# A change to a kernel

A Trainium2 kernel in Tile for eight cores. Each change is traced through the code before it is run; then its result is given, and at the end why.

## The inputs

From the reference program:

~~~python
kernel_name = 'mk_adaln_d1_jaxref_r8_21106e'
~~~

The reference program's inputs, by name, type and shape, before any split over the cores:

~~~text
L0_attn_x: bfloat16 [8, 256, 128]
L0_attn_Wq: bfloat16 [8, 128, 128]
L0_attn_bq: bfloat16 [8, 128]
L0_attn_Wk: bfloat16 [8, 128, 128]
L0_attn_bk: bfloat16 [8, 128]
L0_attn_Wv: bfloat16 [8, 128, 128]
L0_attn_bv: bfloat16 [8, 128]
L0_attn_Wo: bfloat16 [8, 128, 128]
L0_attn_bo: bfloat16 [8, 128]
L0_attn_ln1_s: bfloat16 [8, 128]
L0_attn_ln1_b: bfloat16 [8, 128]
L0_attn_Wf1: bfloat16 [8, 128, 512]
L0_attn_bf1: bfloat16 [8, 512]
L0_attn_Wf2: bfloat16 [8, 512, 128]
L0_attn_bf2: bfloat16 [8, 128]
L0_attn_ln2_s: bfloat16 [8, 128]
L0_attn_ln2_b: bfloat16 [8, 128]
L0_ffn_router_w: bfloat16 [128, 8]
L0_ffn_gate_w: bfloat16 [8, 128, 128]
L0_ffn_up_w: bfloat16 [8, 128, 128]
L0_ffn_down_w: bfloat16 [8, 128, 128]
L0_ffn_shared_gate_w: bfloat16 [128, 256]
L0_ffn_shared_up_w: bfloat16 [128, 256]
L0_ffn_shared_down_w: bfloat16 [256, 128]
L0_c: bfloat16 [8, 128]
L0_wmod: bfloat16 [128, 768]
~~~

## The kernel

This version passes the check below.

~~~python
from concourse import mybir
import concourse.bass as bass
A = mybir.AluOpType
F = mybir.ActivationFunctionType
F32 = mybir.dt.float32
BF = mybir.dt.bfloat16
FR = mybir.dt.float32r
F16 = mybir.dt.float16
NB = 8
def input_shard_spec():
    s = ("core_a", "core_b", "hbm")
    return {"L0_attn_x": (s, None, None), "L0_c": (s, None)}
def kernel(tc, ins, outs):
    nc = tc.nc
    out = outs[0]
    I = {k.replace("L0_attn_", "").replace("L0_ffn_", "").replace("L0_", ""): v for k, v in ins.items()}
    xin = ins["L0_attn_x"]
    V, S, P, T = nc.vector, nc.scalar, nc.gpsimd, nc.tensor
    E_ = mybir.EngineType
    order = tc.manual_schedule(engines={E_.PE, E_.Activation, E_.DVE, E_.Pool, E_.SP})
    with tc.sbuf_pool(name="w", bufs=1) as wp, tc.sbuf_pool(name="t", bufs=2) as tp, tc.psum_pool(name="ps", bufs=1) as pp:
        def sb(shape, dt, name):
            return wp.tile(shape, dt, name=name)
        order.__enter__()
        x_tm = sb([128, 2, 128], BF, "x_tm")
        nc.sync.dma_start(out=x_tm[:], in_=xin[0].rearrange("(p t) f -> p t f", t=2))
        ccol = sb([128, 1], BF, "ccol")
        nc.scalar.dma_start(out=ccol[:], in_=I["c"][:, :].rearrange("o f -> f o"))
        zz = sb([128, 512], BF, "zz")
        V.memset(zz[:], 0.0)
        lnt = sb([128, 128], BF, "lnt")
        V.memset(lnt[:], 0.0)
        lnq = sb([128, 128], BF, "lnq")
        V.memset(lnq[:], 0.0)
        wmod = sb([128, 768], BF, "wmod")
        nc.sync.dma_start(out=wmod[:], in_=I["wmod"][:, :])
        first = sb([128, 4, 128], BF, "first")
        for j, n in enumerate(("Wk", "Wq", "Wv", "Wo")):
            nc.sync.dma_start(out=first[:, j, :], in_=I[n][0])
        S.preload_act_table_set("exp_and_others")
        for j, n in enumerate(("bk", "bq", "bv")):
            nc.scalar.dma_start(out=lnq[32 * j:32 * j + 8, :], in_=I[n][:, :])
        ident = sb([128, 128], BF, "ident")
        P.memset(ident[:], 0.0)
        P.affine_select(out=ident[:], in_=ident[:], compare_op=A.not_equal, fill=1.0, base=0,
                        pattern=[[-1, 128]], channel_multiplier=1)
        BT = sb([128, 768], BF, "BT")
        V.memset(BT[:], 0.0)
        onm = sb([128, 128], BF, "onm")
        V.memset(onm[:], 1.0 / 128)
        onm32 = sb([128, 128], F32, "onm32")
        V.memset(onm32[:], 1.0 / 128)
        onmr = sb([128, 128], FR, "onmr")
        V.tensor_copy(onmr[:], onm[:])
        mhalf = sb([128, 1], F32, "mhalf")
        V.memset(mhalf[:], -0.5)
        epsz = sb([128, 1], F32, "epsz")
        V.memset(epsz[:], 1e-6)
        cen = sb([128, 128], BF, "cen")
        V.tensor_scalar(cen[:], ident[:], 1.0 / 128, None, A.subtract)
        id32 = sb([128, 128], F32, "id32")
        V.tensor_copy(id32[:], ident[:])
        cenr = sb([128, 128], FR, "cenr")
        V.tensor_copy(cenr[:], cen[:])
        cen32 = sb([128, 128], F32, "cen32")
        V.tensor_copy(cen32[:], cen[:])
        W = {}
        for n in ("Wk", "Wq", "Wv", "Wo"):
            W[n] = sb([128, NB, 128], F32, n)
        W["Wf1"] = sb([128, NB, 512], FR, "Wf1")
        W["Wf2"] = sb([128, NB, 4, 128], FR, "Wf2")
        first1 = sb([128, 512], BF, "first1")
        first2 = sb([128, 512], BF, "first2")
        nc.sync.dma_start(out=first1[:], in_=I["Wf1"][0])
        nc.sync.dma_start(out=first2[:].rearrange("p (j d) -> p j d", j=4), in_=I["Wf2"][0].rearrange("(p j) d -> p j d", j=4))
        boff = {"bf1": 256, "bo": 0, "bf2": 128}
        for n, o in boff.items():
            w = 512 if n == "bf1" else 128
            nc.sync.dma_start(out=BT[0:8, o:o + w], in_=I[n][:, :])
        Wb = sb([128, 3, NB, 128], BF, "Wb")
        for j, n in enumerate(("Wk", "Wq", "Wv")):
            nc.sync.dma_start(out=Wb[:, j], in_=I[n].rearrange("b d a -> d b a"))
        def load_block(n, lo, hi):
            if n == "Wf1":
                P.dma_start(out=W[n][:, lo:hi, :], in_=I[n][lo:hi].rearrange("b d a -> d b a"))
            elif n == "Wf2":
                P.dma_start(out=W[n][:, lo:hi], in_=I[n][lo:hi].rearrange("b (p j) d -> p b j d", j=4))
            else:
                P.dma_start(out=W[n][:, lo:hi, :], in_=I[n][lo:hi].rearrange("b d a -> d b a"))
        psK = pp.tile([128, 512], F32, name="psK")
        psQV = pp.tile([128, 512], F32, name="psQV")
        psF = [pp.tile([128, 512], F32, name=f"psF{h}") for h in range(2)]
        psO = [pp.tile([128, 512], F32, name=f"psO{h}") for h in range(2)]
        psL = [pp.tile([128, 512], F32, name=f"psL{h}") for h in range(2)]
        def hs(h):
            return slice(128 * h, 128 * h + 128)
        def bc(col, n):
            return col.to_broadcast([128, n])
        def mm(o, l, r, st, sp):
            T.matmul(o, l, r, start=st, stop=sp)
        def warm(bank, n):
            for _ in range(n):
                mm(bank[:], zz[:, 0:128], zz[:], True, True)
        warm(psK, 3)
        def set_eps(e):
            for h in range(2):
                V.memset(psL[h][:, 128:129], float((128 * e) ** 0.5))
        set_eps(1e-6)
        xT = sb([128, 256], BF, "xT")
        xT32 = sb([128, 256], F32, "xT32")
        st6 = sb([128, 2, 6], F32, "st6")
        mv = sb([128, 2, 2], F32, "mv")
        for h in range(2):
            mm(psO[h][:, 0:128], x_tm[:, h, :], ident[:], True, True)
        warm(psK, 2)
        for h in range(2):
            V.bn_stats(st6[:, h, :], x_tm[:, h, :])
        for h in range(2):
            V.bn_aggr(mv[:, h, :], st6[:, h, :])
        ve = sb([128, 2], F32, "ve")
        V.tensor_scalar(ve[:], mv[:, :, 1], 1e-5, None, A.add)
        r0 = sb([128, 2], F32, "r0")
        P.tensor_tensor(r0[:], ve[:], mhalf[:].to_broadcast([128, 2]), A.pow)
        for j, n in enumerate(("ln1_s", "ln1_b", "ln2_s", "ln2_b")):
            P.dma_start(out=lnt[8 * j:8 * j + 8, :], in_=I[n][:, :])
        for n in ("Wk", "Wq", "Wv", "Wo", "Wf1", "Wf2"):
            load_block(n, 1, 2)
        th = sb([128, 1], F32, "th")
        S.activation(th[:], ccol[:], F.Tanh, scale=0.5)
        for j, n in enumerate(("Wk", "Wq")):
            S.copy(W[n][:, 0, :], first[:, j, :])
        for h in range(2):
            V.tensor_copy(xT[:, hs(h)], psO[h][:, 0:128])
            mm(psF[h][:, 0:128], onm[:], xT[:, hs(h)], True, True)
        sc0 = sb([128, 1], F32, "sc0")
        V.scalar_tensor_tensor(sc0[:], th[:], 1.0, ccol[:], A.add, A.mult)
        scl = sb([128, 1], BF, "scl")
        V.tensor_scalar(scl[:], sc0[:], 0.5, None, A.mult)
        for j in range(6):
            mm(psQV[:, j:j + 1], wmod[:, 128 * j:128 * j + 128], scl[:], True, True)
        warm(psK, 1)
        for h in range(2):
            mm(psL[h][:, 384:512], bc(r0[:, h:h + 1], 128), id32[:], True, True)
        V.tensor_copy(xT32[:], xT[:])
        cs0 = sb([128, 256], F32, "cs0")
        for h in range(2):
            V.scalar_tensor_tensor(cs0[:, hs(h)], psF[h][:, 0:128], -1.0, xT32[:, hs(h)], A.mult, A.add)
        mod = sb([128, 6], F32, "mod")
        V.tensor_copy(mod[:], psQV[:, 0:6])
        onep = sb([128, 6], F32, "onep")
        V.tensor_scalar(onep[:], mod[:], 1.0, None, A.add)
        modb = sb([128, 6], BF, "modb")
        V.tensor_copy(modb[:], mod[:])
        bprev, bprevf = modb[:, 0:1], sb([128, 1], F32, "bprevf")
        V.tensor_copy(bprevf[:], bprev)
        bprevf = bprevf[:]
        xs = tp.tile([128, 256], F32, name="xs")
        for h in range(2):
            V.scalar_tensor_tensor(xs[:, hs(h)], cs0[:, hs(h)], onep[:, 1:2], psL[h][:, 384:512], A.mult, A.mult)
        S.preload_act_table_set("natural_log_exp_and_others")
        for n in range(3):
            mm(psO[1][:, 256 + n:257 + n], first[:, n, :], bprev, n == 0, n == 2)
        mm(psF[0][:, 256:384], lnq[:], ident[:, :], True, True)
        def project(i, x):
            for h in range(2):
                mm(psK[:, hs(h)], W["Wk"][:, i, :], x[:, hs(h)], True, True)
                mm(psQV[:, hs(h)], W["Wq"][:, i, :], x[:, hs(h)], True, True)
        project(0, xs)
        colq = sb([128, 3, 8], F32, "colq")
        V.tensor_copy(colq[:], psF[0][:, 256:352].rearrange("p (n i) -> p n i", n=3)[:, :, 0:8])
        colf = sb([128, 64], F32, "colf")
        bqa = sb([128, 3, 8], F32, "bqa")
        bq1a = sb([128, 3, 8], F32, "bq1a")
        nka = sb([128, 8], F32, "nka")
        def make_bias(src, sl):
            V.tensor_tensor(bqa[:, :, sl], src, colq[:, :, sl], A.add)
            V.tensor_scalar(nka[:, sl], bqa[:, 0, sl], -1.0, None, A.mult)
            V.tensor_scalar(bq1a[:, :, sl], bqa[:, :, sl], 1.0, None, A.add)
        def more_bias():
            make_bias(psO[1][:, 256:280].rearrange("p (n i) -> p n i", n=3)[:, :, 0:7], slice(1, 8))
        make_bias(psO[1][:, 256:259].unsqueeze(2), slice(0, 1))
        for j, n in ((2, "Wv"), (3, "Wo")):
            V.tensor_copy(W[n][:, 0, :], first[:, j, :])
        colb = sb([128, 64], BF, "colb")
        b1rs = sb([128, NB, 2], FR, "b1rs")
        def gates():
            mag = sb([128, 6], F32, "mag")
            V.scalar_tensor_tensor(mag[:], mod[:], -1.0, mod[:], A.mult, A.max)
            V.tensor_scalar(mag[:], mag[:], 0.25, None, A.max)
            sgn = sb([128, 6], F32, "sgn")
            V.tensor_scalar(sgn[:], mod[:], 0.0, 2.0, A.is_ge, A.mult)
            gate = sb([128, 6], F32, "gate")
            V.scalar_tensor_tensor(gate[:], sgn[:], -1.0, mag[:], A.add, A.mult)
            gab = sb([128, 6], BF, "gab")
            V.tensor_copy(gab[:], gate[:])
            sla = sb([128, 1], F32, "sla")
            V.tensor_tensor(sla[:], colf[:, 23:24], gate[:, 2:3], A.mult)
            bla = sb([128, 1], BF, "bla")
            V.tensor_tensor(bla[:], colf[:, 31:32], gate[:, 2:3], A.mult)
            blaf = sb([128, 1], F32, "blaf")
            V.tensor_copy(blaf[:], bla[:])
            return gab, sla, bla, blaf
        rw = sb([128, 8], BF, "rw")
        gw = sb([128, 10, 128], BF, "gw")
        uw = sb([128, 10, 128], BF, "uw")
        dw = sb([128, 10, 128], BF, "dw")
        dws = sb([128, 10, 128], BF, "dws")
        gbB = sb([128, 128], BF, "gbB")
        tri = sb([128, 8, 8], F32, "tri")
        late = []
        for n in ("Wk", "Wq", "Wv", "Wo", "Wf1", "Wf2"):
            late.append(lambda n=n: load_block(n, 2, 4))
        for n in ("Wk", "Wq", "Wv", "Wo", "Wf1", "Wf2"):
            late.append(lambda n=n: load_block(n, 4, 8))
        late.append(lambda: P.dma_start(out=rw[:], in_=I["router_w"][:, :]))
        late.append(lambda: P.dma_start(out=dw[:, 0:8, :], in_=I["down_w"].rearrange("e h f -> h e f")))
        late.append(lambda: P.dma_start(out=dw[:, 8:10, :], in_=I["shared_down_w"].rearrange("(e f) h -> f e h", e=2)))
        for t, n in ((gw, "gate"), (uw, "up")):
            late.append(lambda t=t, n=n: P.dma_start(out=t[:, 0:8, :], in_=I[n + "_w"].rearrange("e h f -> h e f")))
            late.append(lambda t=t, n=n: P.dma_start(out=t[:, 8:10, :], in_=I["shared_" + n + "_w"].rearrange("h (e f) -> h e f", e=2)))
        def load_more(k):
            for _ in range(k):
                if late:
                    late.pop(0)()
        tmv = [psL[h][:, 0:128] for h in range(2)]
        rbv = [psL[h][:, 384:512] for h in range(2)]
        mb1 = [psK[:, 256:384], psQV[:, 0:128]]
        mb2 = [psF[h][:, 0:128] for h in range(2)]
        fv = [psK[:, 0:128], psQV[:, 0:128]]
        pf = [[psF[0], psF[1]], [psO[0], psO[1]]]
        def ln_square(h):
            junk = tp.tile([128, 129], BF, name=f"junk{h}")
            var = tp.tile([128, 1], F32, name=f"var{h}")
            S.activation(junk[:], psL[h][:, 0:129], F.Square, scale=float(128 ** -0.5), accum_out=var[:])
            r = tp.tile([128, 1], F32, name=f"r{h}")
            P.tensor_tensor(r[:], var[:], mhalf[:], A.pow)
            return r
        def ln_center(h, x, bcol, g, mb):
            y = tp.tile([128, 128], F32, name=f"y{h}")
            V.scalar_tensor_tensor(y[:], x[:, hs(h)], bcol, g[:, hs(h)], A.add, A.add)
            cs = tp.tile([128, 128], F32, name=f"cs{h}")
            V.scalar_tensor_tensor(cs[:], mb[h], -1.0, y[:], A.mult, A.add)
            return cs
        def gelu_ln(src, x, bcol, mb, xr=None, brow=None):
            gr = tp.tile([128, 256], FR, name="gr")
            g = tp.tile([128, 256], F32, name="g")
            cs, r = [None, None], [None, None]
            for h in range(2):
                S.activation(gr[:, hs(h)], src[h], F.Gelu_apprx_tanh)
                if xr is not None:
                    mm(tmv[h], bc(brow, 128), cen[:], True, False)
                    mm(tmv[h], xr[:, hs(h)], cenr[:], False, False)
                mm(tmv[h], gr[:, hs(h)], cenr[:], False, True)
            S.activation(g[:, hs(0)], src[0], F.Gelu_apprx_tanh)
            r[0] = ln_square(0)
            S.activation(g[:, hs(1)], src[1], F.Gelu_apprx_tanh)
            r[1] = ln_square(1)
            for h in range(2):
                if xr is not None:
                    mm(mb[h], onm[:], bc(brow, 128), True, False)
                    mm(mb[h], onmr[:], xr[:, hs(h)], False, False)
                mm(mb[h], onmr[:], gr[:, hs(h)], False, True)
                cs[h] = ln_center(h, x, bcol, g, mb)
            return cs, r
        def spread(h, r):
            mm(rbv[h], bc(r[h][:], 128), id32[:], True, True)
        for i in range(NB):
            last = i == NB - 1
            sel = bc(ident[:, i:i + 1], 128)
            wk, wq, wv, wo = (W[n][:, i, :] for n in ("Wk", "Wq", "Wv", "Wo"))
            w1 = W["Wf1"][:, i, :].rearrange("d (f j) -> d j f", j=4)
            def ffn_bias(h):
                for j in range(4):
                    o = pf[h][j // 2][:, 128 * (j % 2):128 * (j % 2) + 128]
                    mm(o, BT[:, 256:768].rearrange("p (f j) -> p j f", j=4)[:, j, :], sel, j % 2 == 0, False)
                    mm(o.rearrange("p (a b) -> p a b", b=2), w1[:, j, :], b1rs[:, i, :].unsqueeze(1).to_broadcast([128, 64, 2]), False, False)
            mm(psO[0][:, 0:256], wv, xs[:], True, True)
            mk = tp.tile([128, 256], F32, name="mk")
            S.activation(mk[:], psK[:, 0:256], F.Relu, scale=-1.0, bias=nka[:, i:i + 1])
            ek = tp.tile([128, 256], F32, name="ek")
            S.activation(ek[:], mk[:], F.Exp, scale=-1.0)
            mq = tp.tile([128, 256], F32, name="mq")
            V.tensor_scalar(mq[:], psQV[:, 0:256], bqa[:, 1, i:i + 1], 0.0, A.add, A.min)
            eq = tp.tile([128, 256], F32, name="eq")
            S.activation(eq[:], mq[:], F.Exp)
            if i == 0:
                S.copy(W["Wf1"][:, 0, :], first1[:])
            xq = tp.tile([128, 256], F32, name="xq")
            V.tensor_scalar(xq[:], psQV[:, 0:256], bq1a[:, 1, i:i + 1], 1.0, A.add, A.max)
            K = tp.tile([128, 256], F32, name="K")
            ks = tp.tile([128, 1], F32, name="ks")
            V.scalar_tensor_tensor(K[:], psK[:, 0:256], bq1a[:, 0, i:i + 1], ek[:], A.add, A.max, accum_out=ks[:])
            Q = tp.tile([128, 256], F32, name="Q")
            V.scalar_tensor_tensor(Q[:], eq[:], -1.0, xq[:], A.add, A.add)
            lz = tp.tile([128, 256], F32, name="lz")
            S.activation(lz[:], Q[:], F.Ln, scale=ks[:], bias=epsz[:])
            z = tp.tile([128, 256], F32, name="z")
            S.activation(z[:], lz[:], F.Exp, scale=-1.0)
            S.preload_act_table(F.Gelu_apprx_tanh)
            kvj = tp.tile([128, 256], F32, name="kvj")
            kv0 = tp.tile([128, 1], F32, name="kv0")
            V.tensor_tensor_reduce(out=kvj[:], in0=K[:], in1=psO[0][:, 0:256], op0=A.mult, op1=A.add,
                                   scale=1.0, scalar=0.0, accum_out=kv0[:])
            kv = tp.tile([128, 1], F32, name="kv")
            V.scalar_tensor_tensor(kv[:], ks[:], bqa[:, 2, i:i + 1], kv0[:], A.mult, A.add)
            if i == 0:
                mm(psL[0][:, 256:320], lnt[:], ident[:, 0:64], True, True)
                V.tensor_copy(colf[:, 0:32], psL[0][:, 256:288])
                V.tensor_copy(b1rs[:], colf[:, 8:16].unsqueeze(2).to_broadcast([128, NB, 2]))
                V.tensor_copy(colb[:, 0:32], colf[:, 0:32])
            b1, b1f = colb[:, 8 + i:9 + i], colf[:, 8 + i:9 + i]
            warm(psO[1], 2)
            for h in range(2):
                mm(tmv[h], bc(bprev, 128), cen[:], True, False)
                mm(tmv[h], xs[:, hs(h)], cen32[:], False, False)
            ffn_bias(0)
            for h in range(2):
                mm(mb1[h], onm[:], bc(bprev, 128), True, False)
            for h in range(2):
                mm(psO[h][:, 0:128], BT[:, 0:128], sel, True, False)
            mm(mb1[0], onm32[:], xs[:, hs(0)], False, False)
            vv = tp.tile([128, 256], F32, name="vv")
            for h in range(2):
                V.scalar_tensor_tensor(vv[:, hs(h)], Q[:, hs(h)], kv[:], z[:, hs(h)], A.mult, A.mult)
                mm(psO[h][:, 0:128], wo, vv[:, hs(h)], False, True)
            mm(mb1[1], onm32[:], xs[:, hs(1)], False, False)
            if i == 0:
                V.tensor_copy(W["Wf2"][:, 0].rearrange("p j d -> p (j d)"), first2[:])
            cs, r = gelu_ln([psO[h][:, 0:128] for h in range(2)], xs, bprevf, mb1)
            ffn_bias(1)
            x1 = tp.tile([128, 256], F32, name="x1")
            x1r = tp.tile([128, 256], FR, name="x1r")
            for h in range(2):
                spread(h, r)
                V.scalar_tensor_tensor(x1r[:, hs(h)], cs[h][:], colf[:, i:i + 1], rbv[h], A.mult, A.mult)
            for h in range(2):
                V.scalar_tensor_tensor(x1[:, hs(h)], cs[h][:], colf[:, i:i + 1], rbv[h], A.mult, A.mult)
            load_more(3)
            for h in range(2):
                mm(fv[h], BT[:, 128:256], sel, True, False)
            hh = tp.tile([128, 2, 512], FR, name="hh")
            for h in range(2):
                for j in range(4):
                    mm(pf[h][j // 2][:, 128 * (j % 2):128 * (j % 2) + 128], w1[:, j, :], x1r[:, hs(h)], False, j % 2 == 1)
                for q in range(2):
                    S.activation(hh[:, h, 256 * q:256 * q + 256], pf[h][q][:, 0:256], F.Gelu_apprx_tanh)
            for h in range(2):
                for j in range(4):
                    mm(fv[h], W["Wf2"][:, i, j, :], hh[:, h, 128 * j:128 * j + 128], False, j == 3)
            if i == 0:
                gab, sla, bla, blaf = gates()
                P.memset(tri[:], 1.0)
                P.affine_select(out=tri[:], in_=tri[:], compare_op=A.is_gt, fill=0.0, base=0,
                                pattern=[[1, 8], [-1, 8]], channel_multiplier=0)
            if i == 1:
                mm(psO[1][:, 256:384], bc(gab[:, 5:6], 128), ident[:], True, True)
                V.tensor_copy(gbB[:], psO[1][:, 256:384])
            if last:
                for h in range(2):
                    V.memset(psO[h][:, 128:129], float((128 * 1e-5) ** 0.5))
                    mm(psO[h][:, 0:128], bc(bla[:], 128), cen[:], True, False)
                    mm(psO[h][:, 0:128], xT[:, hs(h)], cen[:], False, False)
            if 3 <= i:
                k2 = 2 * (i - 3)
                V.tensor_tensor(dws[:, k2:k2 + 2, :], dw[:, k2:k2 + 2, :], gbB[:].unsqueeze(1).to_broadcast([128, 2, 128]), A.mult)
            cs, r = gelu_ln(fv, x1, b1f, mb2, x1r, b1)
            if last:
                S.preload_act_table(F.Silu)
            else:
                S.preload_act_table_set("natural_log_exp_and_others")
            xn = tp.tile([128, 256], F32, name="xs")
            bprev, bprevf = colb[:, 24 + i:25 + i], colf[:, 24 + i:25 + i]
            for h in range(2):
                spread(h, r)
                V.scalar_tensor_tensor(xn[:, hs(h)], cs[h][:], sla[:] if last else colf[:, 16 + i:17 + i], rbv[h], A.mult, A.mult)
            if not last:
                if i == 0:
                    for k in range(7):
                        for n in range(3):
                            mm(psO[1][:, 256 + 8 * n + k:257 + 8 * n + k], Wb[:, n, k + 1, :], colb[:, 24 + k:25 + k], k + n == 0, k + n == 8)
                    more_bias()
                else:
                    warm(psO[1], 1)
                project(i + 1, xn)
                load_more(3)
            xs = xn
        h2p = tp.tile([128, 256], F32, name="h2p")
        h2 = sb([128, 256], F16, "h2")
        lgx = sb([128, 2, 16], F32, "lgx")
        V.memset(lgx[:], -3.0e38)
        top = sb([128, 2, 8], F32, "top")
        V.memset(top[:], -3.0e38)
        cs, r = [], []
        m3 = [psF[h][:, 128:256] for h in range(2)]
        for h in range(2):
            mm(m3[h], onm[:], bc(bla[:], 128), True, False)
            mm(m3[h], onm[:], xT[:, hs(h)], False, False)
        for h in range(2):
            mm(psO[h][:, 0:128], xs[:, hs(h)], cen32[:], False, True)
        for h in range(2):
            junk = tp.tile([128, 129], BF, name=f"junk{h}")
            var = tp.tile([128, 1], F32, name=f"var{h}")
            S.activation(junk[:], psO[h][:, 0:129], F.Square, scale=float(128 ** -0.5), accum_out=var[:])
            t = tp.tile([128, 1], F32, name=f"r{h}")
            P.tensor_tensor(t[:], var[:], mhalf[:], A.pow)
            r.append(t)
            mm(m3[h], onm32[:], xs[:, hs(h)], False, True)
        acc = [psL[h][:, 0:128] for h in range(2)]
        for h in range(2):
            mm(acc[h], xT[:, hs(h)], ident[:], True, False)
            mm(acc[h], bc(bla[:], 128), ident[:], False, False)
        for h in range(2):
            y = tp.tile([128, 128], F32, name=f"y{h}")
            V.scalar_tensor_tensor(y[:], xs[:, hs(h)], blaf[:], xT32[:, hs(h)], A.add, A.add)
            c3 = tp.tile([128, 128], F32, name=f"cs{h}")
            V.scalar_tensor_tensor(c3[:], m3[h], -1.0, y[:], A.mult, A.add)
            cs.append(c3)
        for h in range(2):
            rb3 = psO[h][:, 384:512]
            mm(rb3, bc(r[h][:], 128), id32[:], True, True)
            V.scalar_tensor_tensor(h2p[:, hs(h)], cs[h][:], onep[:, 4:5], rb3, A.mult, A.mult)
        for h in range(2):
            V.tensor_scalar(h2[:, hs(h)], h2p[:, hs(h)], mod[:, 3:4], None, A.add)
        banks = [psF[0], psF[1], psK, psQV]
        seq = [8, 9, 0, 1, 2, 3, 4, 5, 6, 7]
        pool_e = (0, 2)
        sus, pend = {}, {}
        def gate_up(n):
            e, b = seq[n], banks[n % 4]
            mm(b[:, 0:256], gw[:, e, :], h2[:], True, True)
            mm(b[:, 256:512], uw[:, e, :], h2[:], True, True)
            sg = tp.tile([128, 256], BF, name="sg", bufs=5)
            S.activation(sg[:], b[:, 0:256], F.Silu)
            pend[n] = (sg, b)
        def product(n):
            sg, b = pend[n]
            su = tp.tile([128, 256], BF, name="su", bufs=10)
            V.tensor_tensor(su[:], sg[:], b[:, 256:512], A.mult)
            sus[n] = su
        def down(n):
            for h in range(2):
                mm(acc[h], sus[n][:, hs(h)], dws[:, seq[n], :], False, n == 9)
        for h in range(2):
            mm(psO[0][:, 256 + 8 * h:264 + 8 * h], h2[:, hs(h)], rw[:], h == 0, h == 1)
        V.tensor_copy(lgx[:, :, 0:8], psO[0][:, 256:272].rearrange("p (a b) -> p a b", a=2))
        m8 = sb([128, 2, 8], F32, "m8")
        for h in range(2):
            V.max(m8[:, h, :], lgx[:, h, 0:8])
        dl = sb([128, 2, 8], F32, "dl")
        V.tensor_tensor(dl[:], lgx[:, :, 0:8], m8[:, :, 0:1].to_broadcast([128, 2, 8]), A.subtract)
        V.tensor_copy(top[:, :, 0:2], m8[:, :, 0:2])
        gate_up(0)
        th2 = sb([128, 2, 8], F32, "th2")
        S.activation(th2[:], dl[:], F.Tanh, scale=0.5)
        for n in range(1, 4):
            gate_up(n)
        for h in range(2):
            mm(acc[h], xs[:, hs(h)], id32[:], False, False)
        rep = sb([128, 2, 16], F32, "rep")
        for h in range(2):
            V.match_replace(rep[:, h, :], top[:, h, :], lgx[:, h, :], -3.2e38)
        om = sb([128, 2, 8], F32, "om")
        V.tensor_scalar(om[:], th2[:], -1.0, 1.0, A.mult, A.add)
        msk = sb([128, 2, 8], F32, "msk")
        V.tensor_tensor(msk[:], rep[:, :, 0:8], lgx[:, :, 0:8], A.not_equal)
        V.reciprocal(om[:], om[:])
        pe = sb([128, 2, 8], F32, "pe")
        V.scalar_tensor_tensor(pe[:], th2[:], 1.0, om[:], A.add, A.mult)
        sm = sb([128, 2], F32, "sm")
        V.tensor_reduce(sm[:], pe[:], mybir.AxisListType.X, A.add)
        V.tensor_tensor(msk[:], msk[:], pe[:], A.mult)
        ri = sb([128, 2], F32, "ri")
        V.reciprocal(ri[:], sm[:])
        product(0)
        comb = sb([128, 2, 8], BF, "comb")
        V.tensor_tensor(comb[:], msk[:], ri[:].unsqueeze(2).to_broadcast([128, 2, 8]), A.mult)
        combs = sb([128, 8, 256], BF, "combs")
        def comb_rows(k):
            for e in (2 * k, 2 * k + 1):
                for h in range(2):
                    o = 256 * (e % 2) + 128 * h
                    mm(psO[k % 2][:, o:o + 128], bc(comb[:, h, e:e + 1], 128), ident[:], o == 0, o == 384)
            if k < 3:
                S.copy(combs[:, 2 * k:2 * k + 2, :].rearrange("p a b -> p (a b)"), psO[k % 2][:])
        def scale(n):
            e = seq[n]
            sc = tp.tile([128, 256], BF, name="sc", bufs=8)
            (P if e in pool_e else V).tensor_tensor(sc[:], sus[n][:], combs[:, e, :] if e < 6 else psO[1][:, 256 * (e - 6):256 * (e - 6) + 256], A.mult)
            sus[n] = sc
        comb_rows(0)
        gate_up(4)
        product(1)
        gate_up(5)
        product(2)
        gate_up(6)
        comb_rows(1)
        product(3)
        gate_up(7)
        product(4)
        comb_rows(2)
        scale(2)
        scale(3)
        product(5)
        gate_up(8)
        product(6)
        scale(4)
        gate_up(9)
        scale(5)
        down(0)
        down(1)
        comb_rows(3)
        product(7)
        scale(6)
        down(3)
        down(2)
        product(8)
        product(9)
        scale(7)
        down(5)
        down(4)
        down(6)
        scale(8)
        down(7)
        scale(9)
        down(8)
        down(9)
        mine = sb([128, 2, 128], BF, "mine")
        S.copy(mine[:, 0, :], acc[0])
        V.tensor_copy(mine[:, 1, :], acc[1])
        order.__exit__(None, None, None)
        every = sb([128, 8, 256], BF, "every")
        rows = out[:, :, :].rearrange("r (p t) f -> p r (t f)", t=2)
        parts = [slice(32 * j, 32 * j + 32) for j in range(4)]
        with tc.collective(replica_groups=[list(range(8))], shared_outs=[every[:]], sems=4) as cc:
            for s_, recv in zip(parts, cc.sems):
                cc.remote_dma_broadcast_einops(every[s_], mine[s_].rearrange("p a b -> p (a b)"), remote_sem=recv, repeat="R p f -> S p R f")
            for j, (s_, recv) in enumerate(zip(parts, cc.sems)):
                cc.wait_inc(recv, 16, acquire=[every[s_]])
                (nc.sync, S)[j % 2].dma_start(out=rows[s_], in_=every[s_])
~~~

## The check

Each version is built for the chip and then run in the instruction-level simulator with its race detector on. The run must end, and the outputs must be finite and agree with the reference within bounds. A version can fail by a data race, a semaphore race, a deadlock, NaN or inf, wrong values, a read of memory that it has not written, or a refusal by the build. The simulator fills memory that was never written with NaN and refuses most reads of bytes that still belong to an earlier tile. Tile gives a tile its slot at its first write; tiles of one tag take their slots in the order in which the code first writes them, while other ready work may be reordered; a deadlock over slots is found when the kernel is built. The race detector takes semaphore waits and drains, with what follows from them, as order. Queue order serves between TensorE's matmuls and transposes, except in the row-tile case below; on another engine it does not order a compute instruction's write after an earlier compute instruction's read, whatever the distance. It also counts as data races, when nothing orders them, two engines on one PSUM bank and 32-partition quadrant, reads included; two matmuls from different row tiles of one tiling mode into one bank and quadrant; and two Pool instructions in which different Q7 cores both read or both write the same 16 partitions, the cores being counted from each operand's start partition. A wait on an engine's compute instruction covers its earlier compute instructions. Most reads of SBUF or PSUM bytes last written under another tensor's name are refused, padding included.

## Change 1, to the kernel above

~~~diff
--- before.py
+++ after.py
@@ -224,9 +224,10 @@
                     late.pop(0)()
         tmv = [psL[h][:, 0:128] for h in range(2)]
         rbv = [psL[h][:, 384:512] for h in range(2)]
-        mb1 = [psK[:, 256:384], psQV[:, 0:128]]
+        mb1 = [psK[:, 256:384], psQV[:, 256:384]]
         mb2 = [psF[h][:, 0:128] for h in range(2)]
         fv = [psK[:, 0:128], psQV[:, 0:128]]
+        psKQ = [psK, psQV]
         pf = [[psF[0], psF[1]], [psO[0], psO[1]]]
         def ln_square(h):
             junk = tp.tile([128, 129], BF, name=f"junk{h}")
@@ -274,24 +275,39 @@
                     o = pf[h][j // 2][:, 128 * (j % 2):128 * (j % 2) + 128]
                     mm(o, BT[:, 256:768].rearrange("p (f j) -> p j f", j=4)[:, j, :], sel, j % 2 == 0, False)
                     mm(o.rearrange("p (a b) -> p a b", b=2), w1[:, j, :], b1rs[:, i, :].unsqueeze(1).to_broadcast([128, 64, 2]), False, False)
-            mm(psO[0][:, 0:256], wv, xs[:], True, True)
+            if i == 0:
+                mm(psO[0][:, 0:256], wv, xs[:], True, True)
             mk = tp.tile([128, 256], F32, name="mk")
-            S.activation(mk[:], psK[:, 0:256], F.Relu, scale=-1.0, bias=nka[:, i:i + 1])
             ek = tp.tile([128, 256], F32, name="ek")
-            S.activation(ek[:], mk[:], F.Exp, scale=-1.0)
             mq = tp.tile([128, 256], F32, name="mq")
-            V.tensor_scalar(mq[:], psQV[:, 0:256], bqa[:, 1, i:i + 1], 0.0, A.add, A.min)
             eq = tp.tile([128, 256], F32, name="eq")
-            S.activation(eq[:], mq[:], F.Exp)
-            if i == 0:
-                S.copy(W["Wf1"][:, 0, :], first1[:])
             xq = tp.tile([128, 256], F32, name="xq")
-            V.tensor_scalar(xq[:], psQV[:, 0:256], bq1a[:, 1, i:i + 1], 1.0, A.add, A.max)
             K = tp.tile([128, 256], F32, name="K")
             ks = tp.tile([128, 1], F32, name="ks")
-            V.scalar_tensor_tensor(K[:], psK[:, 0:256], bq1a[:, 0, i:i + 1], ek[:], A.add, A.max, accum_out=ks[:])
             Q = tp.tile([128, 256], F32, name="Q")
-            V.scalar_tensor_tensor(Q[:], eq[:], -1.0, xq[:], A.add, A.add)
+            def fmap_k(o, src):
+                V.scalar_tensor_tensor(K[:], src, bq1a[:, 0, i:i + 1], ek[:], A.add, A.max, accum_out=ks[:])
+            if i == 0:
+                S.activation(mk[:], psK[:, 0:256], F.Relu, scale=-1.0, bias=nka[:, i:i + 1])
+                S.activation(ek[:], mk[:], F.Exp, scale=-1.0)
+                V.tensor_scalar(mq[:], psQV[:, 0:256], bqa[:, 1, i:i + 1], 0.0, A.add, A.min)
+                S.activation(eq[:], mq[:], F.Exp)
+                S.copy(W["Wf1"][:, 0, :], first1[:])
+                V.tensor_scalar(xq[:], psQV[:, 0:256], bq1a[:, 1, i:i + 1], 1.0, A.add, A.max)
+                fmap_k(K, psK[:, 0:256])
+                V.scalar_tensor_tensor(Q[:], eq[:], -1.0, xq[:], A.add, A.add)
+            else:
+                for h in range(2):
+                    S.activation(mk[:, hs(h)], kq[:, 0, h, :], F.Relu, scale=-1.0, bias=nka[:, i:i + 1])
+                    V.tensor_scalar(mq[:, hs(h)], kq[:, 1, h, :], bqa[:, 1, i:i + 1], 0.0, A.add, A.min)
+                    S.activation(eq[:, hs(h)], mq[:, hs(h)], F.Exp)
+                    S.activation(ek[:, hs(h)], mk[:, hs(h)], F.Exp, scale=-1.0)
+                    V.tensor_scalar(xq[:, hs(h)], kq[:, 1, h, :], bq1a[:, 1, i:i + 1], 1.0, A.add, A.max)
+                    if h == 0:
+                        scale_x(1)
+                    mm(psO[0][:, hs(h)], wv, xs[:, hs(h)], h == 0, h == 1)
+                V.scalar_tensor_tensor(Q[:], eq[:], -1.0, xq[:], A.add, A.add)
+                fmap_k(K, kq[:, 0, :, :].rearrange("p a b -> p (a b)"))
             lz = tp.tile([128, 256], F32, name="lz")
             S.activation(lz[:], Q[:], F.Ln, scale=ks[:], bias=epsz[:])
             z = tp.tile([128, 256], F32, name="z")
@@ -335,6 +351,9 @@
                 V.scalar_tensor_tensor(x1r[:, hs(h)], cs[h][:], colf[:, i:i + 1], rbv[h], A.mult, A.mult)
             for h in range(2):
                 V.scalar_tensor_tensor(x1[:, hs(h)], cs[h][:], colf[:, i:i + 1], rbv[h], A.mult, A.mult)
+            if not last:
+                for n in ("Wk", "Wq"):
+                    P.tensor_scalar(W[n][:, i + 1, :], W[n][:, i + 1, :], colf[:, 16 + i:17 + i], None, A.mult)
             load_more(3)
             for h in range(2):
                 mm(fv[h], BT[:, 128:256], sel, True, False)
@@ -370,19 +389,33 @@
                 S.preload_act_table_set("natural_log_exp_and_others")
             xn = tp.tile([128, 256], F32, name="xs")
             bprev, bprevf = colb[:, 24 + i:25 + i], colf[:, 24 + i:25 + i]
+            if last:
+                for h in range(2):
+                    spread(h, r)
+                    V.scalar_tensor_tensor(xn[:, hs(h)], cs[h][:], sla[:], rbv[h], A.mult, A.mult)
+                xs = xn
+                break
+            if i == 0:
+                for k in range(7):
+                    for n in range(3):
+                        mm(psO[1][:, 256 + 8 * n + k:257 + 8 * n + k], Wb[:, n, k + 1, :], colb[:, 24 + k:25 + k], k + n == 0, k + n == 8)
+                more_bias()
+            kq = tp.tile([128, 2, 2, 128], F32, name="kq")
+            rbs = tp.tile([128, 256], F32, name="rbs")
+            def scale_x(h, i=i, xn=xn, cs=cs, kq=kq, rbs=rbs):
+                if h == 1:
+                    V.scalar_tensor_tensor(xn[:, hs(h)], cs[h][:], colf[:, 16 + i:17 + i], rbs[:, hs(h)], A.mult, A.mult)
+                V.tensor_tensor(kq[:, :, h, :], psKQ[h][:, 0:256].rearrange("p (n t) -> p n t", n=2),
+                                rbs[:, hs(h)].unsqueeze(1).to_broadcast([128, 2, 128]), A.mult)
             for h in range(2):
                 spread(h, r)
-                V.scalar_tensor_tensor(xn[:, hs(h)], cs[h][:], sla[:] if last else colf[:, 16 + i:17 + i], rbv[h], A.mult, A.mult)
-            if not last:
-                if i == 0:
-                    for k in range(7):
-                        for n in range(3):
-                            mm(psO[1][:, 256 + 8 * n + k:257 + 8 * n + k], Wb[:, n, k + 1, :], colb[:, 24 + k:25 + k], k + n == 0, k + n == 8)
-                    more_bias()
-                else:
-                    warm(psO[1], 1)
-                project(i + 1, xn)
-                load_more(3)
+                (V.tensor_copy, S.copy)[h](rbs[:, hs(h)], rbv[h])
+                if h == 0:
+                    V.scalar_tensor_tensor(xn[:, hs(h)], cs[h][:], colf[:, 16 + i:17 + i], rbs[:, hs(h)], A.mult, A.mult)
+                mm(psKQ[h][:, 0:128], W["Wk"][:, i + 1, :], cs[h][:], True, True)
+                mm(psKQ[h][:, 128:256], W["Wq"][:, i + 1, :], cs[h][:], True, True)
+            scale_x(0)
+            load_more(3)
             xs = xn
         h2p = tp.tile([128, 256], F32, name="h2p")
         h2 = sb([128, 256], F16, "h2")
~~~

### Trace

1. The diff, in order.
   - `mb1[1]` moves from `psQV[:, 0:128]` to `psQV[:, 256:384]`, and the list `psKQ = [psK, psQV]` is new.
   - At the loop head, the `wv` product and the feature map split into an i == 0 form and a two-half form. The latter reads an SBUF tile `kq` and calls `scale_x(1)`.
   - After `x1`, Pool scales `W["Wk"]` and `W["Wq"]` block i+1 in place by `colf[:, 16+i]`.
   - The tail becomes a `last` branch with `break`. The bias block moves ahead of `spread`. New tags `kq` and `rbs` appear, `psKQ[h]` takes the matmuls, and one `warm(psO[1], 1)` goes.

2. Algebra of the new projection. Formerly x = cs·s·r, with s = `colf[:, 16+i]` per partition d and r per token, was multiplied by Wk. Now W[d, :] is scaled by s[d], `cs[h]` is the moving operand, and the result is multiplied by `rbs`. `spread` computes `bc(r)` transposed times identity, so `rbv[p, t]` = r[t] on every partition, which commutes with the sum over d. `lnt` rows 16 to 23 are filled from `ln2_s`, so column 16+i is the right scale. The LN offset enters through `make_bias`, built from `Wb`, a separate bf16 copy that is never scaled. Values agree up to rounding.

3. Layout. `psKQ[h][:, 0:128]` holds K for half h, and `128:256` holds Q. `scale_x` rearranges `"p (n t) -> p n t"` into `kq[:, :, h, :]`, so `kq[:, 0, h]` is K and `kq[:, 1, h]` is Q. `fmap_k` reads `kq[:, 0]` flattened as (h, t), matching `ek` in `hs(h)` order. The biases are `nka`, `bqa[:, 1]`, `bq1a[:, 1]` and `bq1a[:, 0]`, the same as in the i == 0 form.

4. Is W block i+1 loaded, in trace order, before Pool scales it?
   - Block 1 comes from `load_block(n, 1, 2)` ahead of the loop.
   - Trip 0 scales block 1, then its two `load_more(3)` calls issue all six `2:4` loads. Trip 1 scales block 2 and then issues the `4:8` loads.
   - Trip 2 scales block 3, trip 3 scales block 4, and trip 6 scales block 7. Trip 7 is excluded by `not last`.
   - Every scale follows its load, so Tile sees the write and gives the wait. Each block is scaled once, and block 0 stays unscaled for `project(0, xs)`.
   - `colf` is written in trip 0 before the first scale. `dw` is popped in trip 2, before `dws` in trip 3.

5. Is the Pool instruction legal? Operands are SBUF float32 with a `[128, 1]` float32 scalar, all starting at partition 0. The Trainium skill's GPSIMD page bars PSUM, which is not used here, and gives core k partitions 16k to 16k+15, so each core reads and writes its own rows in place. The following matmul on PE is a cross-engine read, for which Tile emits the semaphore. The `pow` instructions on Pool touch other tiles.

6. PSUM groups on `psK` and `psQV`. Could a start clear an open group?
   - `mb1[0]` opens in psK and `mb1[1]` in psQV, and both close inside the first `gelu_ln`. `fv[h]` starts only after that and closes at j == 3.
   - The new pair in `psKQ[h]` are two complete start-and-stop matmuls. The second clears bits, not data, and nothing accumulates afterwards onto the first.
   - For i ≥ 1, `mb1[1]` starts after `scale_x(1)` in trace order, and it uses columns outside 0:256.
   - Both gelu passes read `fv` before the new matmuls overwrite it. Tile's bank tracking orders Scalar, Vector and PE there.

7. `mm(psO[0][:, hs(h)], wv, xs[:, hs(h)], h == 0, h == 1)`: does the second half accumulate onto stale data? By the PSUM page, the first matmul's start clears written bits over the whole bank. It sets only columns 0 to 127, so the second finds 128 to 255 clear and overwrites. Between the two, PE issues nothing to psO[0]. The previous user, `pf[1][0]`, was closed and read. `tensor_tensor_reduce` follows both. This closes on the bits.

8. First writers before readers. Trip 0 writes `kq` half 0 through `scale_x(0)`. At the head of trip 1, h = 0 reads only half 0, and `scale_x(1)` runs before the h = 0 `wv` matmul and before h = 1 reads half 1. `xn` half 0 is written in the tail, half 1 in `scale_x(1)`. The matmul for h = 1 and all later uses of `xs` follow that. `rbs` half 1 is written by `S.copy` in the tail. The closure pins `cs`, `kq`, `rbs`, `xn` and `i` by defaults, so trip 1 uses trip 0's tiles.

9. Slots, with bufs = 2. The `cs1` tile from trip 0's second LN is read at the head of trip 1, while the next `cs1` write takes the other slot. Its own slot is reused only by trip 1's second LN, after that read. `kq`, `rbs` and `xs` get one new tile per trip, and the old readers precede the reuse. The Scalar and Vector exchange at the head (mk, mq, eq, ek, xq, then half 1) depends only on earlier lines, so a schedule in written order has no cycle.

10. Operand rules. The `kq` multiply has one PSUM input and one SBUF broadcast, which is within the VectorE one-PSUM-input rule. Both copies of `rbv` write float32 to SBUF. The matmuls pair float32 with float32. Space grows by 2 × (2048 + 1024) = 6144 bytes per partition, and the weights, expert tiles and temporaries stay far under 208 KiB.

11. Tail. In trip 7 the `last` branch writes both halves of `xn` with `sla`, sets `xs` and breaks, as the final LN expects. In trip 0 the bias block runs before `spread`: psO[1]'s previous gelu group is closed and read, and its bank is not psL. The removed `warm` produced zeros that nothing consumed.

12. Weighing. The riskiest new access is the deferred read of `psQV[:, 0:256]` by `scale_x(1)` one trip later. It closes because the next psQV writer, `mm(mb1[1], onm[:], ...)`, is issued after it, and Tile orders the bank. The split psO[0] group closes on the cleared bits. No fault was found, so the forecast is that the version runs and agrees.

Verdict before the run: it passes the check (chance of passing: 88 in 100).

### Result

The version passed the check.

## Why change 1 passed

A near version read memory that it had not written, or went out of bounds:

~~~text
concourse.bass_interp.WorkerFailure: Worker process crashed during simulation: 1 (exit code 1), 2 (exit code 1), 3 (exit code 1), 4 (exit code 1), 5 (exit code 1), 6 (exit code 1), 7 (exit code 1), 8 (exit code 1)
Worker 1 raised RuntimeError: Attempt to read data for sbuf tensor xs_455 (id: 110) accessed memory that's uninitialized
(The other workers' errors are in this exception's `raised`, and on stderr.)
~~~

From that version to this one:

~~~diff
--- before.py
+++ after.py
@@ -278,7 +278,4 @@
             if i == 0:
                 mm(psO[0][:, 0:256], wv, xs[:], True, True)
-            else:
-                for h in range(2):
-                    mm(psO[0][:, hs(h)], wv, xs[:, hs(h)], h == 0, h == 1)
             mk = tp.tile([128, 256], F32, name="mk")
             ek = tp.tile([128, 256], F32, name="ek")
@@ -309,4 +306,5 @@
                     if h == 0:
                         scale_x(1)
+                    mm(psO[0][:, hs(h)], wv, xs[:, hs(h)], h == 0, h == 1)
                 V.scalar_tensor_tensor(Q[:], eq[:], -1.0, xq[:], A.add, A.add)
                 fmap_k(K, kq[:, 0, :, :].rearrange("p a b -> p (a b)"))
~~~

The weakest place is the second half of `xs` at the head of trips 1 to 7. The tail of trips 0 to 6 now writes only half 0 of `xn`, under `if h == 0:`; half 1 is written inside `scale_x(1)`, which runs in the next trip. Every read of half 1 must therefore be written in the code after that call.

The near version issued both `wv` products before the feature map, so `mm(psO[0][:, hs(h)], wv, xs[:, hs(h)], h == 0, h == 1)` with h = 1 read columns 128 to 255 ahead of any write. Tile draws dependencies from writes already traced and does not pull a later write forward. The run named this: "sbuf tensor xs_455 ... accessed memory that's uninitialized".

In this version the product stands in the h loop, below `if h == 0:` / `scale_x(1)`. The h = 0 product reads half 0, written in the tail; the h = 1 product follows `scale_x(1)`. The later whole-tile uses, such as `mm(tmv[h], xs[:, hs(h)], cen32[:], False, False)`, come after it too.

The deciding rule is the checker's refusal of unwritten memory, shown by the message. That the split product itself overwrites cleanly follows from the PSUM page: start clears the bank's bits, so columns 128 to 255 are overwritten.

On a chip. No chip run of this version is shown, and a pass in the simulator leaves that open.

The trace in hindsight. The forecast was right. Step 8 decided it: half 1 of `xn` is written in `scale_x(1)`, and "The matmul for h = 1 and all later uses of `xs` follow that", which is the order the near version broke. Step 12 ranked the deferred `psQV` read as riskiest, although the near version failed on `xs`; step 8 had closed that one.

Step 4's count holds: trip 0's two `load_more(3)` calls issue 3 + 3 = 6 loads, all of the `2:4` blocks, before trip 1 scales block 2. Recounted, step 10's 2 × (2048 + 1024) = 6144 bytes also holds.

The pass settles the doubts over slots, the in-place Pool scaling and the values.

To carry over. When a change defers part of a tile's write into a later loop trip, check that each read of that part is written in the code after the deferred call, the matmul operands at the trip's head first.
